# A change to a kernel

A Trainium2 kernel in raw Bass. Each change is traced through the code before it is run; then its result is given, and at the end why.

## The inputs

From the reference program:

~~~python
kernel_name = 'mk_flamingo_gated_d1_seqx_r8_7691e2'
~~~

The reference program's inputs, by name, type and shape:

~~~text
x: float32 [8, 56, 128]
ctx_1024: float32 [8, 1500, 128]
g_xattn: float32 [1]
g_ffn: float32 [1]
L0_xattn_w_q: float32 [128, 128]
L0_xattn_w_k: float32 [128, 128]
L0_xattn_w_v: float32 [128, 128]
L0_xattn_w_o: float32 [128, 128]
L0_ffn_gate_w: float32 [8, 128]
L0_ffn_gate_up_w: float32 [8, 1024, 128]
L0_ffn_down_w: float32 [8, 128, 512]
~~~

## The kernel

This version passes the check below. Parts that the changes do not touch are left out, as marked.

~~~python
from contextlib import ExitStack
import concourse.bass as bass
from concourse import mybir
B, TQ, D = 8, 56, 128
TK = 1500
H, HD = 16, 8
E, F = 8, 512
EPS = 1e-5
SCALE = HD ** -0.5
TOK = B * TQ
NR = 4
RT = TOK // NR
KT = -(-TK // 128)
LAST = TK - 128 * (KT - 1)
KPAD = 128 * KT
NCH = 3
CK = 512
PARTS = [(0, CK), (CK, TK - CK)]
G, GC = 4, 4 * TQ
NP, PC = 8, 2 * TQ
SC = H * TQ
VP = 17
VW = VP * (NP - 1) + 32
HP = NP // 2
MR = 96
KR = MR + 2 * HP
MOVES = 16 * 3
NU = 2 * B
RUN = 6
RUNS = KT // RUN
LAST_RUN = 4
LAST_RUNS = KT // LAST_RUN
DEN, NEXT_ROWS, LATER = 6, 13, 10
PV_ALL = RUNS * (NU - 2) + 2 * LAST_RUNS
FIRST_EXP = 3
FIRST_NORM = 3
UM = NCH * HP
AHEAD = 3
RING = UM + 3
RING0 = UM + AHEAD + 3
TAIL = 10
NB = 3
FT = F // 128
OWN = (NR - 1) * RT
COMB_MADE = 11
def chunk(n):
    return CK * n, min(CK, TK - CK * n)
def max_product(n, first):
    if first and n < HP:
        return n, 0
    if first:
        return (n - HP) // 2, 1 + (n - HP) % 2
    return n // NCH, n % NCH
def flamingo_block(nc, x, ctxT, g_attn, g_ffn, wqT, wkT, wvT, wo, gwT, guT, dnT, out):
    f32, f32r = mybir.dt.float32, mybir.dt.float32r
    ALU, ACT, AX = mybir.AluOpType, mybir.ActivationFunctionType, mybir.AxisListType
    with ExitStack() as stack:
        def sb(name, shape, dt=f32):
            return stack.enter_context(nc.sbuf_tensor(name, shape, dt))
        def pb(name, shape):
            return stack.enter_context(nc.psum_tensor(name, shape, f32))
        def sem(name):
            return stack.enter_context(nc.semaphore(name))
# ... lines 64 to 94 left out
        ident = sb("ident", [128, 128])
# ... lines 96 to 99 left out
        pair_mask = sb("pair_mask", [2 * HP, HP])
# ... lines 101 to 103 left out
        before = sb("before", [RT, E, E])
# ... lines 105 to 117 left out
        GATE, UP, DOWN = range(3)
# ... lines 119 to 145 left out
        ctx_begun = [sem("ctx_begun0"), sem("ctx_begun1")]
        ctx_loaded = [sem("ctx_loaded0"), sem("ctx_loaded1")]
        kx_begun = [sem("kx_begun0"), sem("kx_begun1")]
        kx_loaded = [[sem(f"kx_loaded{u}{g}") for g in range(2)] for u in range(4)]
        consts, mask_ready, select_all, cleared, pool_step = map(sem, ("consts", "mask_ready", "select_all", "cleared", "pool_step"))
        scratch_ready = sem("scratch_ready")
        var_ready, rstd_ready, xn_ready, xT_done, xT_saved = map(sem, ("var_ready", "rstd_ready", "xn_ready", "xT_done", "xT_saved"))
        q_done, q_high_saved, q_low_saved, q_full_saved, q_rest_saved = map(
            sem, ("q_done", "q_high_saved", "q_low_saved", "q_full_saved", "q_rest_saved"))
        k_done, k_saved, k_low_saved = map(sem, ("k_done", "k_saved", "k_low_saved"))
        v_done, v_saved = map(sem, ("v_done", "v_saved"))
        kx_ones, qx_ready = map(sem, ("kx_ones", "qx_ready"))
        blank_ready, ident_ready, rows_ready, heads_ready = map(sem, ("blank_ready", "ident_ready", "rows_ready", "heads_ready"))
        scores_done, exp_done, pv_done = map(sem, ("scores_done", "exp_done", "pv_done"))
        max_done, max_taken = map(sem, ("max_done", "max_taken"))
        nm_step = sem("nm_step")
        o_saved, o_norm_ready = map(sem, ("o_saved", "o_norm_ready"))
        ln_step, tanh_ready = map(sem, ("ln_step", "tanh_ready"))
        wo_done, x1_ready = map(sem, ("wo_done", "x1_ready"))
        logits_done, logits_exp, router_step, comb_ready = map(sem, ("logits_done", "logits_exp", "router_step", "comb_ready"))
        combT_done, combT_saved = map(sem, ("combT_done", "combT_saved"))
        select_ready, bc_done, xe_full, xe_high, xe_ready, x_split = map(sem, ("select_ready", "bc_done", "xe_full", "xe_high", "xe_ready", "x_split"))
        weights_high, weights_low, zeros_ready = map(sem, ("weights_high", "weights_low", "zeros_ready"))
        gate_done, up_done, gelu_ready, hact_full, hact_high, hact_ready, down_done = map(
            sem, ("gate_done", "up_done", "gelu_ready", "hact_full", "hact_high", "hact_ready", "down_done"))
        y_saved, yT_done, out_ready, stored = map(sem, ("y_saved", "yT_done", "out_ready", "stored"))
        block = stack.enter_context(nc.Block())
        def bc(ap, shape):
            return ap.to_broadcast(shape)
        def nxt(i, par, k):
            return i + (par + k) // 2, (par + k) % 2
        def batch(i, par):
            return 2 * i + par
        def unit(i, par, h):
            return 4 * i + 2 * par + h
        def ring(u, k):
            return RING0 + RING * u + k
        def ahead(i, par, h, k):
            i1, par1 = nxt(i, par, (h + k) // 2)
            return i1, par1, (h + k) % 2
        def counts(eng, *values):
            for v in values:
                if not isinstance(v, int):
                    eng.lower_val(v)
            return values
        def weights_of(kind, e):
            return [gu_sb[:, e, 0:F], gu_sb[:, e, F:2 * F], dn_sb[:, e, :, :].rearrange("p j d -> p (j d)")][kind]
        def block_diagonal(eng, b, par, h):
            src = q_parts[:, 2 * h:2 * h + 2, bass.ds(TQ * b, TQ)].bitcast(f32).unsqueeze(2)
            mask = head_mask[0:MR, :].unsqueeze(1).unsqueeze(3)
            return eng.tensor_tensor(qx[0:MR, par, 2 * h:2 * h + 2, :].rearrange("p g (h c) -> p g h c", h=4),
                                     bc(src, [MR, 2, 4, TQ]), bc(mask, [MR, 2, 4, TQ]), ALU.mult)
        def move_keys(eng, par, h, g, part, landed):
            start, size = part
            r = 32 * (2 * h + g)
            for row, src in ((0, k_high), (1, k_low), (2, k_high)):
                eng.dma_start(kx[32 * row:32 * row + 32, 2 * par + h, g, start:start + size].bitcast(f32),
                              src[r:r + 32, par, start:start + size].bitcast(f32)).then_inc(landed, 16)
        @block.sync
        def _(sp):
            def move_unit(par, h):
                for g in range(2):
                    move_keys(sp, par, h, g, (0, TK), kx_loaded[2 * par + h][g])
# ... lines 209 to 228 left out
            sp.dma_start(wo_sb[:, :, :], wo).then_inc(wo_loaded, 16)
            def body(i, par, ctx_next=True):
                b = batch(i, par)
                if ctx_next:
                    sp.wait_ge(v_done, NCH * (b + 2))
                    sp.dma_start(ctx_sb[:, 1 - par, 0:TK], ctxT[b + 3]).then_inc(ctx_loaded[1 - par], 16)
                sp.wait_ge(k_low_saved, NCH * (b + 3))
                sp.wait_ge(scores_done, KT * (2 * b + 1))
                move_unit(par, 0)
                sp.wait_ge(scores_done, KT * (2 * b + 2))
                move_unit(par, 1)
                load_expert(b)
            def load_expert(e):
                sp.dma_start(gu_sb[:, e, :], guT[:, e, :]).then_inc(ffn_loaded, 16)
                sp.dma_start(dn_sb[:, e, :, :], dnT[:, e, :, :]).then_inc(ffn_loaded, 16)
# ... lines 244 to 254 left out
        def _(pool):
            steps = [0]
            def serial(ins):
                steps[0] += 1
                ins.then_inc(pool_step, 1)
                pool.wait_ge(pool_step, steps[0])
# ... lines 261 to 277 left out
            def ones_rows(slot):
                nc.gpsimd.memset(kx[MR:128, slot, :, :].bitcast(f32), 1.0).then_inc(kx_ones, 1)
                pool.wait_ge(kx_ones, slot + 1)
            pool.wait_ge(xn_ready, NR)
            ones_rows(0)
# ... lines 283 to 293 left out
            def stage(b, par, h):
                block_diagonal(nc.gpsimd, b, par, h).then_inc(qx_ready, 1)
            def k_rest(b, par, n):
                start, size = chunk(n)
                pool.wait_ge(k_saved, 2 * (NCH * b + n + 1))
                nc.gpsimd.tensor_tensor(k_low[:, par, start:start + size], k_full[:, start:start + size],
                                        k_high[:, par, start:start + size].bitcast(f32), ALU.subtract
                                        ).then_inc(k_low_saved, 1)
# ... lines 302 to 316 left out
            k_rest(1, 1, 0)
            pool.wait_ge(nm_step, 3)
            k_rest(1, 1, 1)
            k_rest(1, 1, 2)
            pool.wait_ge(k_low_saved, 2 * NCH)
            ones_rows(2)
            ones_rows(3)
            def normalise(i, par, h, turn=RING + DEN):
                u = unit(i, par, h)
                half = "p (s c) -> p s c"
                pool.wait_ge(max_taken, ring(u, turn) + 1)
                nc.gpsimd.tensor_tensor(o_norm[:, i, 2 * h:2 * h + 2, par, :],
                                        o_sb[:, PC * h:PC * h + PC].rearrange(half, s=2),
                                        inv_den[:, PC * h:PC * h + PC].rearrange(half, s=2), ALU.mult
                                        ).then_inc(o_norm_ready, 1)
            def body(i, par):
                b = batch(i, par)
                pool.wait_ge(scores_done, KT * 2 * b + 1)
                stage(b + 1, 1 - par, 1)
                k_rest(b + 2, par, 0)
                pool.wait_ge(scores_done, KT * (2 * b + 1))
                stage(b + 2, par, 0)
                k_rest(b + 2, par, 1)
                k_rest(b + 2, par, 2)
                normalise(i, par, 0)
                normalise(i, par, 1)
            with pool.Fori(0, B // 2 - 1) as i:
                body(i, 0)
                body(i, 1)
            pool.wait_ge(scores_done, KT * (NU - 4) + 1)
            stage(B - 1, 1, 1)
            normalise(3, 0, 0)
            def weights_rest(kind, e, par, made):
                pool.wait_ge(weights_high, made)
                nc.gpsimd.tensor_tensor(weight_parts[:, kind, par, 1, :], weights_of(kind, e),
                                        weight_parts[:, kind, par, 0, :].bitcast(f32), ALU.subtract
                                        ).then_inc(weights_low, 1)
            def split_weights(kind, e, made):
                nc.gpsimd.tensor_copy(weight_parts[:, kind, e, 0, :], weights_of(kind, e)).then_inc(weights_high, 1)
                weights_rest(kind, e, e, made)
            def select(e, par):
                nc.gpsimd.tensor_copy(expert_now[:, par, :], expert_sel[:, e, :].bitcast(f32)).then_inc(select_ready, 1)
            pool.wait_ge(ffn_loaded, 16 * (1 + 2 * E))
            pool.wait_ge(scores_done, KT * (NU - 2))
            split_weights(GATE, 0, 1)
            normalise(3, 0, 1, RING + LAST_RUN)
            pool.wait_ge(nm_step, 3 * NU)
            split_weights(GATE, 1, 2)
            pool.wait_ge(var_ready, 2)
            nc.gpsimd.tensor_tensor(rstd[:, 0:NR - 1], var_eps[:, 0:NR - 1], minus_half[:, 0:NR - 1], ALU.pow
                                    ).then_inc(rstd_ready, 1)
            pool.wait_ge(xn_ready, 2 * NR - 1)
            split_weights(UP, 0, 3)
            split_weights(DOWN, 0, 4)
            normalise(3, 1, 0, TAIL + 1)
            pool.wait_ge(var_ready, 3)
            nc.gpsimd.tensor_tensor(rstd[:, NR - 1:NR], var_eps[:, NR - 1:NR], minus_half[:, NR - 1:NR], ALU.pow
                                    ).then_inc(rstd_ready, 1)
            pool.wait_ge(select_all, 1)
            weights_rest(GATE, 2, 0, 5)
            def expert(i, par):
                e = batch(i, par)
                pool.wait_ge(xe_ready, e + 1)
                select(e + 1, 1 - par)
                weights_rest(UP, e + 1, 1 - par, 3 * e + 6)
                weights_rest(GATE, e + 3, 1 - par, 3 * e + 7)
                pool.wait_ge(hact_ready, FT * e + 2)
                weights_rest(DOWN, e + 1, 1 - par, 3 * e + 8)
            def last_expert(i, par):
                e = batch(i, par)
                pool.wait_ge(xe_ready, e + 1)
                select(e + 1, 1 - par)
                weights_rest(UP, e + 1, 1 - par, e + 16)
# ... lines 390 to 396 left out
        def _(act):
# ... lines 398 to 401 left out
            nc.scalar.activation(scratch[:, :], scratch[:, :], ACT.Exp).then_inc(exp_done, FIRST_EXP)
            def k_copy(b, par, n, bank, whole=True):
                start, size = chunk(n)
                act.wait_ge(k_done, NCH * b + n + 1)
                nc.scalar.activation(k_high[:, par, start:start + size], bank[:, 0:size], ACT.Copy
                                     ).then_inc(k_saved, 1 if whole else 2)
                if whole:
                    nc.scalar.activation(k_full[:, start:start + size], bank[:, 0:size], ACT.Copy).then_inc(k_saved, 1)
            def keys_moved(i, par):
                for h in range(2):
                    for g in range(2):
                        act.wait_ge(kx_loaded[2 * par + h][g], MOVES * (i + 1))
            def v_copy(b, par, n):
                act.wait_ge(v_done, 3 * b + n + 1)
                dst = v_sb[:, par, 4 * n:4 * n + 4, 0:VP * NP].rearrange("k t (p c) -> k t p c", p=NP)[:, :, :, 0:16]
                src = misc_ps[:, :].rearrange("k (t p c) -> k t p c", t=4, p=NP)
                nc.scalar.activation(dst, src, ACT.Copy).then_inc(v_saved, 1)
            def exp_tile(i, par, h, t):
                act.wait_ge(scores_done, KT * unit(i, par, h) + t + 1)
                nc.scalar.activation(probs[:, (KT * h + t) % 8, :], score_ps[:, t % 3, 0:SC // 2],
                                     ACT.Exp, scale=SCALE).then_inc(exp_done, 1)
            def o_copy(i, par, h, attended=None):
                u = unit(i, par, h)
                act.wait_ge(o_norm_ready, u + FIRST_NORM - 1)
                act.wait_ge(pv_done, RUNS * (u + 1) if attended is None else attended)
                nc.scalar.activation(o_sb[:, PC * h:PC * h + PC], o_ps[:, PC * h:PC * h + PC], ACT.Copy
                                     ).then_inc(o_saved, 1)
            def q_copy(g):
                act.wait_ge(q_done, g + 1)
                nc.scalar.activation(q_parts[:, g, :], q_banks[g][0:MR, 0:TOK], ACT.Copy).then_inc(q_high_saved, 1)
# ... lines 432 to 451 left out
            def evacuate(i, par, h, c):
# ... lines 453 to 458 left out
                else:
# ... lines 460 to 462 left out
                    k_copy(b + 2, par, 2 if h else c // 2, misc_ps)
            def attention(i, par, h, jobs=(evacuate, evacuate, evacuate)):
                for t in range(RUN):
                    exp_tile(i, par, h, t)
                if jobs[0]:
                    jobs[0](i, par, h, 0)
                if jobs[1]:
                    jobs[1](i, par, h, 1)
                for t in range(RUN, KT):
                    exp_tile(i, par, h, t)
                if jobs[2]:
                    jobs[2](i, par, h, 2)
                o_copy(i, par, h)
            def last_values(i, par, h, c):
                v_copy(B - 1, 1, 1 + c)
            with act.Fori(0, B // 2 - 1) as i:
# ... lines 479 to 494 left out
            def weights_copy(kind, e, par):
                nc.scalar.activation(weight_parts[:, kind, par, 0, :], weights_of(kind, e), ACT.Copy).then_inc(weights_high, 1)
            def gelu(e, par, j, banks=gate_banks):
                act.wait_ge(gate_done, FT * e + j + 1)
                nc.scalar.activation(gelu_sb[:, par, j, :], banks[j % len(banks)][:, 0:TOK], ACT.Gelu).then_inc(gelu_ready, 1)
# ... lines 500 to 513 left out
            nc.scalar.activation(combT, max_ps[0:16, 1, 0:TOK], ACT.Copy).then_inc(combT_saved, 1)
            def expert(i, par, split_down=True, split_gate=True):
                e = batch(i, par)
                def hact_copy(j):
                    act.wait_ge(hact_full, FT * e + j + 1)
                    nc.scalar.activation(hact_parts[:, j, 0, :], hact[:, j, :], ACT.Copy).then_inc(hact_high, 1)
# ... lines 520 to 543 left out
        def _(dve):
            ln = [0]
            def layer_norm(src, turn, first, end, between=None):
                for r in range(first, end):
                    nc.vector.bn_stats(stats[:, r, :], src[:, r, :]).then_inc(ln_step, 1)
# ... lines 549 to 556 left out
                if between:
                    between()
                dve.wait_ge(rstd_ready, turn)
                for r in range(first, end):
                    nc.vector.tensor_scalar(xn[:, r, :], src[:, r, :], mean_var[:, r, 0:1], rstd[:, r:r + 1],
                                            ALU.subtract, ALU.mult).then_inc(xn_ready, 1)
            def attended(turn, first, end):
                for r in range(first, end):
                    dve.wait_ge(wo_done, r + 1)
                    nc.vector.scalar_tensor_tensor(x1[:, r, :], token_banks[r][0:RT, :], tanh_g[0:RT, 0:1],
                                                   x_sb[:, r, :], ALU.mult, ALU.add).then_inc(x1_ready, 1)
                dve.wait_ge(x1_ready, end)
                layer_norm(x1, turn, first, end)
            def k_rest(b, n, bank):
                start, size = chunk(n)
                dve.wait_ge(k_saved, 2 * (NCH * b + n + 1))
                nc.vector.tensor_tensor(k_low[:, 0, start:start + size], bank[:, 0:size],
                                        k_high[:, 0, start:start + size].bitcast(f32), ALU.subtract
                                        ).then_inc(k_low_saved, 1)
            def take_max(turn, bank, n, first=False, turns=1):
                p, c = max_product(n, first)
                size = chunk(c)[1]
                dve.wait_ge(max_done, turn + 1)
                nc.vector.reduce_max(part_max[:, p, c:c + 1], max_ps[0:PC, bank, 0:size],
                                     AX.X).then_inc(max_taken, turns)
            def negate_max(v, taken):
                dve.wait_ge(max_taken, taken)
                nc.vector.tensor_reduce(neg_max[:, :], part_max[:, :, :], AX.X, ALU.max, negate=True).then_inc(nm_step, 1)
                dve.wait_ge(nm_step, 3 * v + 1)
                nc.vector.tensor_copy(neg_max_parts[:, 0, :], neg_max[:, :]).then_inc(nm_step, 1)
                dve.wait_ge(nm_step, 3 * v + 2)
                nc.vector.tensor_tensor(neg_max_parts[:, 1, :], neg_max[:, :], neg_max_parts[:, 0, :].bitcast(f32),
                                        ALU.subtract).then_inc(nm_step, 1)
                dve.wait_ge(nm_step, 3 * v + 3)
            def max_rows(turn, bank, par, h, turns=1):
                dve.wait_ge(max_done, turn + 1)
                dst = qx[MR:KR, par, 2 * h:2 * h + 2, :].rearrange("r g (p c) -> r (g p) c", p=2)
                full = [2 * HP, HP, PC]
                nc.vector.tensor_tensor(dst, bc(max_ps[0:2 * HP, bank, 0:PC].unsqueeze(1), full),
                                        bc(pair_mask[:, :].unsqueeze(2), full), ALU.mult).then_inc(max_taken, turns)
            def invert(u, h, turn, bank):
                dve.wait_ge(o_norm_ready, u + FIRST_NORM - 1)
                dve.wait_ge(max_done, turn + 1)
                nc.vector.reciprocal(inv_den[:, PC * h:PC * h + PC], max_ps[:, bank, 0:PC]).then_inc(max_taken, 1)
            nc.vector.memset(blank, 0.0).then_inc(blank_ready, 1)
            nc.vector.memset(scratch[:, :], 0.0).then_inc(scratch_ready, 1)
            nc.vector.memset(ctx_sb[:, 0, TK:KPAD], 0.0).then_inc(o_norm_ready, 1)
            nc.vector.memset(ctx_sb[:, 1, TK:KPAD], 0.0).then_inc(o_norm_ready, FIRST_NORM - 1)
            nc.vector.memset(o_sb[:, PC:2 * PC], 1.0).then_inc(o_saved, 1)
            values = v_sb[:, :, :, 0:VP * NP].rearrange("k a t (p c) -> k (a t) p c", p=NP)
            nc.vector.memset(values[:, :, :, VP - 1:VP], 1.0).then_inc(cleared, 1)
            nc.vector.memset(v_sb[:, :, :, VP * NP:VW], 1.0).then_inc(cleared, 1)
            dve.wait_ge(x_loaded, 16)
            def copy_selectors():
                dve.wait_ge(heads_ready, 1)
                nc.vector.tensor_reduce(head_mask[:, :], head_mask3[:, :, :].rearrange("p g h -> p h g"), AX.X,
                                        ALU.add).then_inc(mask_ready, 1)
                dve.wait_ge(rows_ready, 1)
                nc.vector.tensor_copy(expert_sel[:, :, :], bc(row_mask[:, :].unsqueeze(2), [16, E, 128])).then_inc(select_all, 1)
            layer_norm(x_sb, 1, 0, NR, copy_selectors)
            def q_rest(g):
                dve.wait_ge(q_high_saved, g + 1)
                low = q_parts[64:MR, g, :]
                nc.vector.tensor_tensor(low, q_banks[g][64:MR, 0:TOK], low.bitcast(f32),
                                        ALU.subtract).then_inc(q_low_saved, 1)
# ... lines 622 to 624 left out
            q_rest(1)
            k_rest(0, 2, score_ps[:, 2, :])
            dve.wait_ge(mask_ready, 1)
            dve.wait_ge(q_low_saved, 2)
            block_diagonal(nc.vector, 0, 0, 0).then_inc(qx_ready, 1)
            for n in range(UM):
                take_max(n, n % 3, n, first=True)
            negate_max(0, UM)
            take_max(UM, 0, 0)
            take_max(UM + 1, 1, 1)
            max_rows(UM + 2, 2, 0, 0)
            for n in range(2, AHEAD):
                take_max(UM + 1 + n, (1 + n) % 3, n, turns=3 if n == AHEAD - 1 else 1)
            def attention(i, par, h):
                u = unit(i, par, h)
                for n in range(RUN):
                    take_max(ring(u, n), n % 3, AHEAD + n)
                invert(u - 1, 1 - h, ring(u, DEN), DEN % 3)
                for n in range(RUN + AHEAD, UM):
                    take_max(ring(u, n - 2), (n - 2) % 3, n)
                negate_max(u + 1, ring(u, LATER))
                for n in range(AHEAD):
                    take_max(ring(u, LATER + n), (LATER + n) % 3, n)
                max_rows(ring(u, NEXT_ROWS), NEXT_ROWS % 3, *ahead(i, par, h, 1)[1:], turns=2)
            def last_but_one(u):
                for n in range(LAST_RUN):
                    take_max(ring(u, n), n % 3, AHEAD + n)
                invert(u - 1, 1, ring(u, LAST_RUN), LAST_RUN % 3)
                for n in range(LAST_RUN + 1, TAIL):
                    take_max(ring(u, n), n % 3, AHEAD + n - 1)
                negate_max(u + 1, ring(u, TAIL))
                max_rows(ring(u, TAIL), TAIL % 3, 1, 1)
            with dve.Fori(0, B // 2 - 1) as i:
                attention(i, 0, 0)
                attention(i, 0, 1)
                attention(i, 1, 0)
                attention(i, 1, 1)
            attention(3, 0, 0)
            attention(3, 0, 1)
            last_but_one(NU - 2)
            dve.wait_ge(tanh_ready, 1)
            attended(2, 0, NR - 1)
            invert(NU - 2, 0, ring(NU - 2, TAIL + 1), (TAIL + 1) % 3)
            invert(NU - 1, 1, ring(NU - 2, TAIL + 2), (TAIL + 2) % 3)
            dve.wait_ge(max_taken, ring(NU - 2, TAIL + 2) + 1)
            nc.vector.tensor_tensor(o_norm[:, NR - 1, 2:4, 1, :], o_sb[:, PC:2 * PC].rearrange("p (s c) -> p s c", s=2),
                                    inv_den[:, PC:2 * PC].rearrange("p (s c) -> p s c", s=2), ALU.mult
                                    ).then_inc(o_norm_ready, 1)
            def x_rest(first, end, saved):
                dve.wait_ge(xT_saved, saved)
                nc.vector.tensor_tensor(x_low[:, first:end], xnT[:, first:end], x_high[:, first:end].bitcast(f32),
                                        ALU.subtract).then_inc(x_split, 1)
            nc.vector.memset(zeros.bitcast(f32), 0.0).then_inc(zeros_ready, 1)
            x_rest(0, OWN, 3)
# ... lines 679 to 681 left out
            def serial(ins):
                steps[0] += 1
                ins.then_inc(router_step, 1)
                dve.wait_ge(router_step, steps[0])
# ... lines 686 to 706 left out
            def x_expert_full(e, par):
                dve.wait_ge(bc_done, e + 1)
                nc.vector.tensor_tensor(x_expert, max_ps[:, par, 0:TOK], xnT[:, :], ALU.mult).then_inc(xe_full, 1)
            def x_expert_copy(e, par):
                dve.wait_ge(xe_full, e + 1)
                nc.vector.tensor_copy(x_expert_high[:, par, :], x_expert).then_inc(xe_high, 1)
            def x_expert_rest(e, par):
                dve.wait_ge(xe_high, e + 1)
                nc.vector.tensor_tensor(x_expert_low[:, par, :], x_expert, x_expert_high[:, par, :].bitcast(f32),
                                        ALU.subtract).then_inc(xe_ready, 1)
# ... lines 717 to 719 left out
            def expert(i, par):
                e = batch(i, par)
                def product(j):
                    gated, multiplied = counts(dve, FT * e + j + 1, FT * e + j + 1)
                    dve.wait_ge(gelu_ready, gated)
                    dve.wait_ge(up_done, multiplied)
                    nc.vector.tensor_tensor(hact[:, j, :], up_banks[j % NB][:, 0:TOK], gelu_sb[:, par, j, :],
                                            ALU.mult).then_inc(hact_full, 1)
                def rest(j):
                    dve.wait_ge(hact_high, FT * e + j + 1)
                    nc.vector.tensor_tensor(hact_parts[:, j, 1, :], hact[:, j, :],
                                            hact_parts[:, j, 0, :].bitcast(f32), ALU.subtract).then_inc(hact_ready, 1)
# ... lines 732 to 745 left out
            def late_product(e, j):
                dve.wait_ge(up_done, FT * e + j + 1)
                nc.vector.tensor_tensor(hact_late[e % 2][:, j, :], up_banks[j % NB][:, 0:TOK], gelu_sb[:, e % 2, j, :],
                                        ALU.mult).then_inc(hact_full, 1)
            dve.wait_ge(gelu_ready, FT * (E - 1))
            late_product(E - 2, 0)
# ... lines 752 to 760 left out
            for r in range(NR):
                dve.wait_ge(yT_done, r + 1)
                nc.vector.scalar_tensor_tensor(out_sb[:, r, :], out_banks[r][0:RT, 0:D], tanh_g[0:RT, 1:2],
                                               x1[:, r, :], ALU.mult, ALU.add).then_inc(out_ready, 1)
        @block.tensor
        def _(pe):
            def k_project(b, par, n, bank):
                start, size = chunk(n)
                nc.tensor.matmul(bank[:, 0:size], wk_sb[:, :], ctx_sb[:, par, start:start + size],
                                 start=True, stop=True).then_inc(k_done, 1)
            def v_project(par, n):
                for k in range(4):
                    t = 4 * n + k
                    last = nc.tensor.matmul(misc_ps[:, 128 * k:128 * k + 128], ctx_sb[:, par, 128 * t:128 * t + 128],
                                            wv_sb[:, :], start=True, stop=True)
                last.then_inc(v_done, 1)
            def scores(i, par, h, t, rows=0):
                if t == 0:
                    pe.wait_ge(max_taken, rows)
                    pe.wait_ge(kx_ones, 2 * par + h + 1)
                pe.wait_ge(exp_done, KT * unit(i, par, h) + t + FIRST_EXP - 2)
                m = 128 if t < KT - 1 else LAST
                for g in range(2):
                    last = nc.tensor.matmul(score_ps[0:m, t % 3, GC * g:GC * g + GC],
                                            kx[0:KR, 2 * par + h, g, 128 * t:128 * t + m],
                                            qx[0:KR, par, 2 * h + g, :], start=True, stop=True)
                last.then_inc(scores_done, 1)
            def next_bank(turn):
                pe.wait_ge(max_taken, turn - 2)
            def max_scores(i, par, h, n, turn, bank, first=False, turns=1):
                v, slot = unit(i, par, h), 2 * par + h
                p, c = max_product(n, first)
                start, size = chunk(c)
                if n == 0:
                    pe.wait_ge(qx_ready, v + 1)
                if not first and n % 6 == 0:
                    pe.wait_ge(kx_loaded[slot][n // 6], MOVES * (i + 1))
                if not first or n >= 3:
                    next_bank(turn)
                nc.tensor.matmul(max_ps[0:PC, bank, 0:size], qx[0:MR, par, 2 * h + p // 2, PC * (p % 2):PC * (p % 2) + PC],
                                 kx[0:MR, slot, p // 2, start:start + size], start=True, stop=True
                                 ).then_inc(max_done, turns)
            def attend(i, par, h, q, run=RUN):
                u = unit(i, par, h)
                if q == 0 and h == 0:
                    pe.wait_ge(v_saved, NCH * (batch(i, par) + 1))
                pe.wait_ge(exp_done, KT * u + run * (q + 1) + FIRST_EXP)
                for t in range(run * q, run * q + run):
                    m = 128 if t < KT - 1 else LAST
                    for j in range(HP):
                        p = HP * h + j
                        last = nc.tensor.matmul(o_ps[32 * j:32 * j + 32, PC * h:PC * h + PC],
                                                v_sb[0:m, par, t, VP * p:VP * p + 32],
                                                probs[0:m, (KT * h + t) % 8, PC * j:PC * j + PC],
                                                start=(t == 0), stop=(t == KT - 1), skip_group_check=True)
                last.then_inc(pv_done, 1)
            def transpose_max(v, turn, bank, turns=1):
                pe.wait_ge(nm_step, 3 * (v + 1))
                next_bank(turn)
                nc.tensor.matmul(max_ps[0:2 * HP, bank, 0:PC],
                                 neg_max_parts[:, :, :].bitcast(f32).rearrange("t a p -> t (a p)"),
                                 ident[0:PC, 0:PC], start=True, stop=True).then_inc(max_done, turns)
            def denominators(u, h, turn, bank):
                pe.wait_ge(o_saved, u + 2)
                next_bank(turn)
                nc.tensor.matmul(max_ps[:, bank, 0:PC], den_sel[:, :], o_sb[:, PC * h:PC * h + PC], start=True, stop=True
                                 ).then_inc(max_done, 1)
            def project(i, par, h, c):
                b = batch(i, par)
                if h == 0 and c == 0:
                    pe.wait_ge(ctx_loaded[par], 16 * (i + 2))
                    pe.wait_ge(v_saved, NCH * (b + 1) + 1)
# ... lines 833 to 842 left out
                else:
                    pe.wait_ge(v_saved, NCH * (b + 2))
                    v_project(par, 0)
            def last_values(i, par, h, c):
                if c < 2:
                    pe.wait_ge(v_saved, NCH * (B - 1) + 1 + c)
                    v_project(1, 1 + c)
# ... lines 850 to 865 left out
            def q_project(g):
                nc.tensor.matmul(q_banks[g][0:MR, 0:TOK], wq_sb[:, g, :], xnT[:, :], start=True, stop=True
                                 ).then_inc(q_done, 1)
# ... lines 869 to 876 left out
            for n in range(UM):
# ... lines 878 to 882 left out
                if n in (2, 4, 6):
                    if n == 2:
                        pe.wait_ge(q_full_saved, 2)
                    else:
                        pe.wait_ge(v_saved, n // 2 - 1)
                    v_project(0, n // 2 - 1)
                if n in (8, 10, 11):
                    if n == 8:
                        pe.wait_ge(ctx_loaded[1], 16)
                        pe.wait_ge(k_low_saved, NCH)
                    k_project(1, 1, (n - 7) // 2, score_ps[:, (n - 7) // 2, :])
            max_scores(0, 0, 1, 0, UM, 0)
            max_scores(0, 0, 1, 1, UM + 1, 1)
            pe.wait_ge(v_saved, NCH)
            v_project(1, 0)
            transpose_max(0, UM + 2, 2)
            for n in range(2, AHEAD):
                max_scores(0, 0, 1, n, UM + 1 + n, (1 + n) % 3, turns=3 if n == AHEAD - 1 else 1)
            pe.wait_ge(k_saved, 4 * NCH)
            pe.wait_ge(consts, 1)
            def attention(i, par, h, rows, job=project):
                u = unit(i, par, h)
                u1, u2 = ahead(i, par, h, 1), ahead(i, par, h, 2)
                for t in range(RUN):
                    max_scores(*u1, AHEAD + t, ring(u, t), t % 3)
                    scores(i, par, h, t, rows)
                job(i, par, h, 0)
                denominators(u - 1, 1 - h, ring(u, DEN), DEN % 3)
                attend(i, par, h, 0)
                job(i, par, h, 1)
                for n in range(RUN + AHEAD, UM):
                    max_scores(*u1, n, ring(u, n - 2), (n - 2) % 3)
                    scores(i, par, h, n - AHEAD)
                for n in range(AHEAD):
                    max_scores(*u2, n, ring(u, LATER + n), (LATER + n) % 3)
                    scores(i, par, h, KT - AHEAD + n)
                job(i, par, h, 2)
                transpose_max(u + 1, ring(u, NEXT_ROWS), NEXT_ROWS % 3, turns=2)
                attend(i, par, h, 1)
            def project_out(r, normalised):
                pe.wait_ge(o_norm_ready, normalised)
                for n in range(4):
                    last = nc.tensor.matmul(token_banks[r][0:RT, :], o_norm[:, r, n, :, :].rearrange("p b c -> p (b c)"),
                                            wo_sb[:, n, :], start=(n == 0), stop=(n == 3))
                last.then_inc(wo_done, 1)
            def project_row(i, par, h, c):
                project_out(c, FIRST_NORM + 4 * (c + 1))
            def transpose_tokens(first, end, ready):
                for r in range(first, end):
                    pe.wait_ge(xn_ready, ready + r + 1)
                    last = nc.tensor.matmul(xT_ps[:, RT * r:RT * r + RT], xn[:, r, :], ident[0:RT, 0:RT],
                                            start=True, stop=True)
                last.then_inc(xT_done, 1)
            def rows_of(i, par, h):
                return ring(unit(i, par, h) - 1, NEXT_ROWS + 1)
            with pe.Fori(0, B // 2 - 1) as i:
                for par in range(2):
                    for h in range(2):
                        attention(i, par, h, rows_of(i, par, h))
            attention(3, 0, 0, rows_of(3, 0, 0), last_values)
            pe.wait_ge(v_saved, NCH * B)
            pe.wait_ge(wo_loaded, 16)
            attention(3, 0, 1, rows_of(3, 0, 1), project_row)
            def last_scores(h, first, end):
                for t in range(first, end):
                    scores(3, 1, h, t, rows_of(3, 1, 0) if h == 0 else ring(NU - 2, TAIL) + 1)
            def last_max(n, turn):
                max_scores(3, 1, 1, n, ring(NU - 2, turn), turn % 3)
            def keep_warm(times):
                for _ in range(times):
                    nc.tensor.matmul(o_ps[:, 0:128], den_sel[:, :], den_sel[:, :], start=True, stop=True)
            for t in range(LAST_RUN):
                last_max(AHEAD + t, t)
                last_scores(0, t, t + 1)
            denominators(NU - 3, 1, ring(NU - 2, LAST_RUN), LAST_RUN % 3)
            for t in range(4, 7):
                last_max(AHEAD + t, t + 1)
                last_scores(0, t, t + 1)
            attend(3, 1, 0, 0, LAST_RUN)
            for t in range(7, 9):
                last_max(AHEAD + t, t + 1)
                last_scores(0, t, t + 1)
            last_scores(0, 9, 11)
            attend(3, 1, 0, 1, LAST_RUN)
            transpose_max(NU - 1, ring(NU - 2, TAIL), TAIL % 3)
            last_scores(0, 11, KT)
            last_scores(1, 0, 3)
            attend(3, 1, 0, 2, LAST_RUN)
            last_scores(1, 3, 6)
            denominators(NU - 2, 0, ring(NU - 2, TAIL + 1), (TAIL + 1) % 3)
            last_scores(1, 6, 7)
            attend(3, 1, 1, 0, LAST_RUN)
            last_scores(1, 7, 11)
            attend(3, 1, 1, 1, LAST_RUN)
            transpose_tokens(0, NR - 1, NR)
            last_scores(1, 11, KT)
            attend(3, 1, 1, 2, LAST_RUN)
            denominators(NU - 1, 1, ring(NU - 2, TAIL + 2), (TAIL + 2) % 3)
            def route(first, end):
                for r in range(first, end):
                    nc.tensor.matmul(max_ps[0:RT, 2, E * r:E * r + E], xnT[:, RT * r:RT * r + RT], gw_sb[:, :],
                                     start=True, stop=True).then_inc(logits_done, 1)
            keep_warm(2)
            pe.wait_ge(xT_saved, 2)
            pe.wait_ge(ffn_loaded, 16 * (1 + 2 * E))
            pe.wait_ge(max_taken, ring(NU - 2, TAIL + 1) + 1)
            route(0, NR - 1)
            project_out(NR - 1, FIRST_NORM + NU)
            keep_warm(9)
            transpose_tokens(NR - 1, NR, NR)
            keep_warm(2)
            pe.wait_ge(xT_saved, 4)
            route(NR - 1, NR)
            def product3(out, w_high, w_low, high, low, start=True, stop=True):
                nc.tensor.matmul(out, w_high, high, start=start, stop=False, skip_group_check=True)
                nc.tensor.matmul(out, w_high, low, start=False, stop=False, skip_group_check=True)
                return nc.tensor.matmul(out, w_low, high, start=False, stop=stop, skip_group_check=True)
            def parts(kind, par, j):
                return [weight_parts[:, kind, par, s, 128 * j:128 * j + 128] for s in range(2)]
            def gate(par, j, banks=gate_banks):
                product3(banks[j % len(banks)][:, 0:TOK], *parts(GATE, par, j), x_high, x_low).then_inc(gate_done, 1)
            def spread_weight(e, par):
                pe.wait_ge(select_ready, e)
                pe.wait_ge(combT_saved, 1)
                nc.tensor.matmul(max_ps[:, par, 0:TOK], expert_now[:, par, :], combT, start=True, stop=True
                                 ).then_inc(bc_done, 1)
            def spread_first():
                pe.wait_ge(router_step, COMB_MADE)
                for r in range(NR):
                    last = nc.tensor.matmul(max_ps[:, 0, RT * r:RT * r + RT], bc(comb[:, r, 0:1], [RT, 128]),
                                            ident[0:RT, 0:RT], start=True, stop=True)
                last.then_inc(bc_done, 1)
# ... lines 1015 to 1019 left out
            for j in range(FT):
                pe.wait_ge(gelu_ready, j + 1 if j < 2 else FT + j - 1)
                gate(1, j)
                if j == 1:
# ... lines 1024 to 1032 left out
            def up(e, par, j):
                if j >= NB:
                    pe.wait_ge(hact_full, FT * e + j - NB + 1)
                product3(up_banks[j % NB][:, 0:TOK], *parts(UP, par, j), x_expert_high[:, par, :],
                         x_expert_low[:, par, :]).then_inc(up_done, 1)
            def expert(i, par):
                e = batch(i, par)
                def next_gate(j):
                    pe.wait_ge(gelu_ready, FT * (e + 2) + j - 1)
                    gate(par, j)
                def down(j):
                    pe.wait_ge(hact_ready, FT * e + j + 1)
                    product3(o_ps[:, 0:TOK], *parts(DOWN, par, j), hact_parts[:, j, 0, :], hact_parts[:, j, 1, :],
                             start=False, stop=False).then_inc(down_done, 1)
# ... lines 1047 to 1064 left out
            def late_down(e, j):
                pe.wait_ge(hact_full, FT * e + j + 1)
                nc.tensor.matmul(o_ps[:, 0:TOK], dn_sb[:, e, j, :], hact_late[e % 2][:, j, :], start=False,
                                 stop=e == E - 1 and j == FT - 1, skip_group_check=True).then_inc(down_done, 1)
            for e in (E - 2, E - 1):
                pe.wait_ge(xe_ready, e + 1)
# ... lines 1071 to 1078 left out
            for r in range(NR):
                nc.tensor.matmul(out_banks[r][0:RT, 0:D], yT[:, RT * r:RT * r + RT], ident[:, :],
                                 start=True, stop=True).then_inc(yT_done, 1)
def kernel(x, ctx_1024, g_xattn, g_ffn, L0_xattn_w_q, L0_xattn_w_k, L0_xattn_w_v, L0_xattn_w_o,
           L0_ffn_gate_w, L0_ffn_gate_up_w, L0_ffn_down_w):
# ... lines 1084 to 1086 left out
    layout = np.ascontiguousarray
    def heads_apart(rows):
        blocks = np.zeros((4, 32, 4, D), np.float32)
        for s in range(2):
            for i in range(2):
                for j in range(4):
                    h = 2 * (4 * s + j) + i
                    blocks[j, HD * i:HD * i + HD, 2 * s + i] = rows[HD * h:HD * h + HD]
        return blocks.reshape(128, 4, D)
    arrays = {
# ... lines 1097 to 1100 left out
        "wqT": layout(np.tile(np.asarray(L0_xattn_w_q).T.reshape(D, G, 1, 32), (1, 1, 3, 1)).reshape(D, G, MR)),
# ... lines 1102 to 1110 left out
    args = [nc.dram_tensor(f"in_{n}", a.shape, f32, kind="ExternalInput").ap() for n, a in arrays.items()]
    result = nc.dram_tensor("out_0", (RT, NR, D), f32, kind="ExternalOutput").ap()
# ... lines 1113 to 1116 left out
~~~

## The check

Each version is built for the chip and then run in the instruction-level simulator with its race detector on. The run must end, and the outputs must be finite and agree with the reference within bounds. A version can fail by a data race, a semaphore race, a deadlock, NaN or inf, wrong values, a read of memory that it has not written, or a refusal by the build. The simulator fills memory that was never written with NaN and refuses most reads of bytes that still belong to an earlier tile.

## Change 1, to the kernel above

~~~diff
--- before.py
+++ after.py
@@ -30,14 +30,14 @@
 RUNS = KT // RUN
 LAST_RUN = 4
 LAST_RUNS = KT // LAST_RUN
-DEN, NEXT_ROWS, LATER = 6, 13, 10
+DEN, LATER, ROWS_BANK = 6, 10, 1
 PV_ALL = RUNS * (NU - 2) + 2 * LAST_RUNS
 FIRST_EXP = 3
 FIRST_NORM = 3
 UM = NCH * HP
 AHEAD = 3
 RING = UM + 3
-RING0 = UM + AHEAD + 3
+RING0 = UM + AHEAD
 TAIL = 10
 NB = 3
 FT = F // 128
@@ -158,7 +158,8 @@
         blank_ready, ident_ready, rows_ready, heads_ready = map(sem, ("blank_ready", "ident_ready", "rows_ready", "heads_ready"))
         scores_done, exp_done, pv_done = map(sem, ("scores_done", "exp_done", "pv_done"))
         max_done, max_taken = map(sem, ("max_done", "max_taken"))
-        nm_step = sem("nm_step")
+        nm_step, rows_made = map(sem, ("nm_step", "rows_made"))
+        rows_done = sem("rows_done")
         o_saved, o_norm_ready = map(sem, ("o_saved", "o_norm_ready"))
         ln_step, tanh_ready = map(sem, ("ln_step", "tanh_ready"))
         wo_done, x1_ready = map(sem, ("wo_done", "x1_ready"))
@@ -588,12 +589,12 @@
                 nc.vector.tensor_tensor(neg_max_parts[:, 1, :], neg_max[:, :], neg_max_parts[:, 0, :].bitcast(f32),
                                         ALU.subtract).then_inc(nm_step, 1)
                 dve.wait_ge(nm_step, 3 * v + 3)
-            def max_rows(turn, bank, par, h, turns=1):
-                dve.wait_ge(max_done, turn + 1)
+            def max_rows(v, bank, par, h):
+                dve.wait_ge(rows_done, v + 1)
                 dst = qx[MR:KR, par, 2 * h:2 * h + 2, :].rearrange("r g (p c) -> r (g p) c", p=2)
                 full = [2 * HP, HP, PC]
                 nc.vector.tensor_tensor(dst, bc(max_ps[0:2 * HP, bank, 0:PC].unsqueeze(1), full),
-                                        bc(pair_mask[:, :].unsqueeze(2), full), ALU.mult).then_inc(max_taken, turns)
+                                        bc(pair_mask[:, :].unsqueeze(2), full), ALU.mult).then_inc(rows_made, 1)
             def invert(u, h, turn, bank):
                 dve.wait_ge(o_norm_ready, u + FIRST_NORM - 1)
                 dve.wait_ge(max_done, turn + 1)
@@ -631,10 +632,9 @@
                 take_max(n, n % 3, n, first=True)
             negate_max(0, UM)
             take_max(UM, 0, 0)
+            max_rows(0, 2, 0, 0)
             take_max(UM + 1, 1, 1)
-            max_rows(UM + 2, 2, 0, 0)
-            for n in range(2, AHEAD):
-                take_max(UM + 1 + n, (1 + n) % 3, n, turns=3 if n == AHEAD - 1 else 1)
+            take_max(UM + 2, 2, 2)
             def attention(i, par, h):
                 u = unit(i, par, h)
                 for n in range(RUN):
@@ -644,8 +644,8 @@
                     take_max(ring(u, n - 2), (n - 2) % 3, n)
                 negate_max(u + 1, ring(u, LATER))
                 for n in range(AHEAD):
-                    take_max(ring(u, LATER + n), (LATER + n) % 3, n)
-                max_rows(ring(u, NEXT_ROWS), NEXT_ROWS % 3, *ahead(i, par, h, 1)[1:], turns=2)
+                    take_max(ring(u, LATER + n), (LATER + n) % 3, n, turns=3 if n == AHEAD - 1 else 1)
+                max_rows(u + 1, ROWS_BANK, *ahead(i, par, h, 1)[1:])
             def last_but_one(u):
                 for n in range(LAST_RUN):
                     take_max(ring(u, n), n % 3, AHEAD + n)
@@ -653,7 +653,7 @@
                 for n in range(LAST_RUN + 1, TAIL):
                     take_max(ring(u, n), n % 3, AHEAD + n - 1)
                 negate_max(u + 1, ring(u, TAIL))
-                max_rows(ring(u, TAIL), TAIL % 3, 1, 1)
+                max_rows(u + 1, TAIL % 3, 1, 1)
             with dve.Fori(0, B // 2 - 1) as i:
                 attention(i, 0, 0)
                 attention(i, 0, 1)
@@ -774,10 +774,11 @@
                     last = nc.tensor.matmul(misc_ps[:, 128 * k:128 * k + 128], ctx_sb[:, par, 128 * t:128 * t + 128],
                                             wv_sb[:, :], start=True, stop=True)
                 last.then_inc(v_done, 1)
-            def scores(i, par, h, t, rows=0):
-                if t == 0:
-                    pe.wait_ge(max_taken, rows)
-                    pe.wait_ge(kx_ones, 2 * par + h + 1)
+            def begin(i, par, h):
+                pe.wait_ge(rows_made, unit(i, par, h) + 1)
+                if par == 0 and h == 1:
+                    pe.wait_ge(kx_ones, 4)
+            def scores(i, par, h, t):
                 pe.wait_ge(exp_done, KT * unit(i, par, h) + t + FIRST_EXP - 2)
                 m = 128 if t < KT - 1 else LAST
                 for g in range(2):
@@ -814,12 +815,12 @@
                                                 probs[0:m, (KT * h + t) % 8, PC * j:PC * j + PC],
                                                 start=(t == 0), stop=(t == KT - 1), skip_group_check=True)
                 last.then_inc(pv_done, 1)
-            def transpose_max(v, turn, bank, turns=1):
+            def transpose_max(v, turn, bank):
                 pe.wait_ge(nm_step, 3 * (v + 1))
                 next_bank(turn)
                 nc.tensor.matmul(max_ps[0:2 * HP, bank, 0:PC],
                                  neg_max_parts[:, :, :].bitcast(f32).rearrange("t a p -> t (a p)"),
-                                 ident[0:PC, 0:PC], start=True, stop=True).then_inc(max_done, turns)
+                                 ident[0:PC, 0:PC], start=True, stop=True).then_inc(rows_done, 1)
             def denominators(u, h, turn, bank):
                 pe.wait_ge(o_saved, u + 2)
                 next_bank(turn)
@@ -893,19 +894,23 @@
                     k_project(1, 1, (n - 7) // 2, score_ps[:, (n - 7) // 2, :])
             max_scores(0, 0, 1, 0, UM, 0)
             max_scores(0, 0, 1, 1, UM + 1, 1)
+            transpose_max(0, UM + 2, 2)
             pe.wait_ge(v_saved, NCH)
             v_project(1, 0)
-            transpose_max(0, UM + 2, 2)
-            for n in range(2, AHEAD):
-                max_scores(0, 0, 1, n, UM + 1 + n, (1 + n) % 3, turns=3 if n == AHEAD - 1 else 1)
+            pe.wait_ge(rows_made, 1)
+            max_scores(0, 0, 1, 2, UM + 2, 2)
+            pe.wait_ge(kx_ones, 1)
             pe.wait_ge(k_saved, 4 * NCH)
             pe.wait_ge(consts, 1)
-            def attention(i, par, h, rows, job=project):
+            def attention(i, par, h, job=project):
                 u = unit(i, par, h)
                 u1, u2 = ahead(i, par, h, 1), ahead(i, par, h, 2)
-                for t in range(RUN):
+                begin(i, par, h)
+                for t in range(RUN - 1):
                     max_scores(*u1, AHEAD + t, ring(u, t), t % 3)
-                    scores(i, par, h, t, rows)
+                    scores(i, par, h, t)
+                scores(i, par, h, RUN - 1)
+                max_scores(*u1, AHEAD + RUN - 1, ring(u, RUN - 1), (RUN - 1) % 3)
                 job(i, par, h, 0)
                 denominators(u - 1, 1 - h, ring(u, DEN), DEN % 3)
                 attend(i, par, h, 0)
@@ -913,11 +918,13 @@
                 for n in range(RUN + AHEAD, UM):
                     max_scores(*u1, n, ring(u, n - 2), (n - 2) % 3)
                     scores(i, par, h, n - AHEAD)
-                for n in range(AHEAD):
+                for n in range(AHEAD - 1):
                     max_scores(*u2, n, ring(u, LATER + n), (LATER + n) % 3)
                     scores(i, par, h, KT - AHEAD + n)
+                scores(i, par, h, KT - 1)
+                max_scores(*u2, AHEAD - 1, ring(u, LATER + AHEAD - 1), (LATER + AHEAD - 1) % 3, turns=3)
                 job(i, par, h, 2)
-                transpose_max(u + 1, ring(u, NEXT_ROWS), NEXT_ROWS % 3, turns=2)
+                transpose_max(u + 1, ring(u, LATER + AHEAD), ROWS_BANK)
                 attend(i, par, h, 1)
             def project_out(r, normalised):
                 pe.wait_ge(o_norm_ready, normalised)
@@ -933,19 +940,19 @@
                     last = nc.tensor.matmul(xT_ps[:, RT * r:RT * r + RT], xn[:, r, :], ident[0:RT, 0:RT],
                                             start=True, stop=True)
                 last.then_inc(xT_done, 1)
-            def rows_of(i, par, h):
-                return ring(unit(i, par, h) - 1, NEXT_ROWS + 1)
             with pe.Fori(0, B // 2 - 1) as i:
                 for par in range(2):
                     for h in range(2):
-                        attention(i, par, h, rows_of(i, par, h))
-            attention(3, 0, 0, rows_of(3, 0, 0), last_values)
+                        attention(i, par, h)
+            attention(3, 0, 0, last_values)
             pe.wait_ge(v_saved, NCH * B)
             pe.wait_ge(wo_loaded, 16)
-            attention(3, 0, 1, rows_of(3, 0, 1), project_row)
+            attention(3, 0, 1, project_row)
             def last_scores(h, first, end):
                 for t in range(first, end):
-                    scores(3, 1, h, t, rows_of(3, 1, 0) if h == 0 else ring(NU - 2, TAIL) + 1)
+                    if t == 0:
+                        begin(3, 1, h)
+                    scores(3, 1, h, t)
             def last_max(n, turn):
                 max_scores(3, 1, 1, n, ring(NU - 2, turn), turn % 3)
             def keep_warm(times):
~~~

### Trace

1. The hunks in order.
 - Constants: `NEXT_ROWS` goes, `ROWS_BANK = 1` comes. With UM = 12, AHEAD = 3 and RING = 15, `RING0` drops from 18 to 15.
 - Semaphores: `rows_made` and `rows_done` are added.
 - `max_rows` waits on `rows_done` and increments `rows_made`; it no longer touches `max_done` or `max_taken`.
 - DVE prelude: rows of unit 0 are made between turns 12 and 13, and turn 14 in bank 2 takes product 2.
 - DVE `attention`: the last LATER take counts 3, then `max_rows(u + 1, ROWS_BANK, ...)`.
 - `last_but_one`: `max_rows(u + 1, TAIL % 3, 1, 1)`.
 - PE: `begin` replaces the waits at t == 0, and `transpose_max` increments `rows_done` by 1.
 - PE prelude and `attention` are reordered, and `last_scores` is changed to match.

2. Does the prelude reach `RING0`? The old total was 12 + 1 + 1 + 1 (rows) + 3 = 18. The start of the loop's body at lines 878 to 882 is left out, but those totals fix it at 12 turns. The new total is 12 + 1 + 1 + 1 = 15 for `max_done` (turns 12, 13, 14) and also for `max_taken`. Both equal `RING0`.

3. Is bank 2 safe in the prelude? `transpose_max(0, UM + 2, 2)` waits `nm_step` 3 and `max_taken` 12, so turn 11, the last user of bank 2, has been read. `max_rows` waits `rows_done` 1. PE then waits `rows_made` 1 before product 2 overwrites bank 2. DVE takes turn 12, makes the rows, then takes 13 and 14. PE issues 12, 13 and the transpose without needing take 13, since `next_bank(13)` needs 11 and `next_bank(14)` needs 12. No cycle forms, and the bank is ordered by `rows_made`.

4. Does an ordinary unit still advance 15? Turns are 0..5, DEN = 6, 7..9, and 10..12, thirteen in all. The last counts 3 on PE (`turns=3` in `max_scores`) and 3 on DVE (`turns=3 if n == AHEAD - 1 else 1`), giving 15. Unit 0 starts at 15, unit 1 at 30, unit 7 at 120, unit 14 at 225.

5. Can bank 1 be overwritten around the rows? `transpose_max(u + 1, ring(u, 13), 1)` waits `max_taken >= ring(u, 11)`, so turn 10, in bank 1, is taken. For u = 0 that is 26, reached when turn 25 is taken. The next user of bank 1 is turn ring(u+1, 1), issued after `begin` waits `rows_made >= u + 2`. Turn ring(u+1, 0) uses bank 0 and waits `ring(u, 13)`, a value crossed only by the +3 of the take of turn 12, which was itself the bank 0 reader. Bank 1 is closed by `begin`.

6. Are the rows in qx ordered against the scores? `max_rows` writes `qx[MR:KR, ...]` after `rows_done`; in `attention` that transpose follows all scores of unit u on PE. The Trainium skill's TensorE page says matmuls start and complete in program order, so earlier readers of that qx slot are finished. The new scores follow `rows_made`. Counts run v = 0 in the prelude, 1..14 from units 0..13, and 15 from `last_but_one`, matching `begin` thresholds 1..16.

7. Do the ones rows of kx still have a producer? `pe.wait_ge(kx_ones, 1)` precedes unit 0, and `pe.wait_ge(kx_ones, 4)` precedes unit 1 and covers later slots. Pool reaches `ones_rows(3)` after `k_rest(1, 1, ...)`, `nm_step` 3 and `k_low_saved` 6. None of the printed waits there needs a score of unit 1.

8. Does swapping a score and a max product at t = 5 and at t = 11 matter? They use different PSUM tensors, `score_ps` and `max_ps`, each with its own wait. DVE takes keep their turn order. The swap closes there.

9. Is the tail counted consistently? At unit 14, `ring(14, 0)` = 225. PE issues max turns 0..3, denominators at turn 4, then turns 5..9. Thus `max_done` = 225 + 10 = 235. DVE takes 4, inverts 1, takes 5 (`range(LAST_RUN + 1, TAIL)`), so `max_taken` = 235. `negate_max(15, ring(14, 10))` waits 235 and passes.

10. Next comes `transpose_max(NU - 1, ring(NU - 2, TAIL), TAIL % 3)`. It formerly incremented `max_done` by its default of 1, to ring(14, 11). It now ends in `.then_inc(rows_done, 1)`, so `max_done` stays 235. Likewise `max_rows(u + 1, TAIL % 3, 1, 1)` leaves `max_taken` at 235. Ordinary units replaced their two lost counts through `turns=3`; `last_max` passes no turns, so nothing replaces this one.

11. Following the two remaining turns: `denominators(NU - 2, 0, ring(NU - 2, TAIL + 1), ...)` waits `max_taken >= 234`, runs, and makes `max_done` 236. DVE `invert(NU - 2, 0, ring(NU - 2, TAIL + 1), 2)` waits `max_done >= 236 + 1 = 237`. It can be released only by the second denominators.

12. Does PE get there? `transpose_tokens(0, NR - 1, NR)` needs `xn_ready` from `attended(2, 0, NR - 1)`, which DVE runs before `invert`, so it is met. `denominators(NU - 1, 1, ring(14, 12), 0)` needs `max_taken >= 235`, met, and `o_saved >= 17`. The final `o_copy` supplies that with `o_norm_ready >= 17`, which is 3 initial counts plus units 0..13. PE therefore issues it and `max_done` becomes 237.

13. The first tail invert then runs, bringing `max_taken` to 236. The second, `invert(NU - 1, 1, ring(NU - 2, TAIL + 2), ...)`, first waits `o_norm_ready >= 15 + 2`, already met, and then `max_done >= 237 + 1 = 238`. No later printed line increments `max_done`: router, spread and expert products use `logits_done`, `bc_done` and others. DVE waits for ever.

14. Do other engines break this? PE `pe.wait_ge(max_taken, ring(NU - 2, TAIL + 1) + 1)` needs 237, but only 236 is reached. Pool `normalise(3, 1, 0, TAIL + 1)` waits for the same 237. All three engines are stuck, and the missing 237th `max_taken` can come only from the blocked DVE invert. Left-out parts of `evacuate`, `expert` and the like do not supply it: the old tail matched these constants exactly, and the change removed one increment on each semaphore.

15. Could a race be met before that? Tail bank 1 holds the rows after turn 7 was taken (`max_taken >= 233`). Bank 2 gets denominators after turn 8, bank 0 after turn 9. Each is ordered by `next_bank`. No earlier conflict was found in the prelude or the ring.

16. Weighing: the steady ring and the prelude are consistent. The tail is short by one on both `max_done` and `max_taken`, on every schedule. The forecast is a hang, with DVE waiting for `max_done` 238 at the last invert while PE and Pool wait for `max_taken` 237.

Verdict before the run: it deadlocks (chance of passing: 3 in 100).

### Result

The version deadlocked.

~~~text
DeadlockException: Deadlock detected!
simulate(): machine quiescent with 59 timeline(s) still parked — deadlock:
  core 0 I-1144: parked on SemWait { wait: SyncWait { sync_type: semaphore, id: 130, ant_name: Some("xT_done"), wait_mode: sem_ge_imm, wait_value: Some(3), wait_reg: None }, receive_overhead_ns: 8 }
  core 0 I-1865: parked on SemWait { wait: SyncWait { sync_type: semaphore, id: 151, ant_name: Some("max_done"), wait_mode: sem_ge_imm, wait_value: Some(238), wait_reg: None }, receive_overhead_ns: 7 }
[cut]
~~~

## Trying a fix

Steps 10 to 14 found this fault: the printed part parks one instruction on `max_done` 238, and `xT_done` 3 likely waits behind the stuck PE. The repair supplies one count on each of `max_done` and `max_taken` at turn 9, as ordinary units do, so every later constant stays valid.

~~~diff
--- before.py
+++ after.py
@@ -652,5 +652,5 @@
                 invert(u - 1, 1, ring(u, LAST_RUN), LAST_RUN % 3)
                 for n in range(LAST_RUN + 1, TAIL):
-                    take_max(ring(u, n), n % 3, AHEAD + n - 1)
+                    take_max(ring(u, n), n % 3, AHEAD + n - 1, turns=2 if n == TAIL - 1 else 1)
                 negate_max(u + 1, ring(u, TAIL))
                 max_rows(u + 1, TAIL % 3, 1, 1)
@@ -955,5 +955,5 @@
                     scores(3, 1, h, t)
             def last_max(n, turn):
-                max_scores(3, 1, 1, n, ring(NU - 2, turn), turn % 3)
+                max_scores(3, 1, 1, n, ring(NU - 2, turn), turn % 3, turns=2 if turn == TAIL - 1 else 1)
             def keep_warm(times):
                 for _ in range(times):
~~~

Turn 9 lifts both semaphores from 234 to 236, so the two denominators give `max_done` 237 and 238 and the inverts give `max_taken` 237 and 238. The early count could open a bank too soon, but turns 7, 8 and 9 are taken before banks 1, 2 and 0 are reused, and `rows_made` covers the rows. What remains is a fault after the tail that the deadlock hid, which is unlikely since the later counts equal the old ones. Chance of passing: 93 in 100.

The patched version passed the check.

The run confirms the cause: with the tail's missing count supplied, the check passes, and no second fault shows (the patched version was not run on a chip). The patch cures the fault. It adds no order and gives up no part of the change, since `rows_done` and `rows_made` still carry the rows. Lowering the tail's `TAIL + 1` and `TAIL + 2` turns by one in every wait, with the banks kept, is another place to mend.

## Why change 1 failed

The rule, that a wait above every increment the program makes never passes, follows from the code's arithmetic. Before the change the tail's `transpose_max` added one count to `max_done` and its `max_rows` added one to `max_taken`, which kept the later absolute thresholds in reach. A chip would hang too (not run): the Trainium skill's page on debugging hangs lists unsatisfiable semaphore waits as a cause.

The trace in hindsight. The forecast was right. Step 10 decided it, and steps 11 to 13 carried it to the parked wait on `max_done`. Step 2 rests on the left-out start of the first PE loop's body, fixed there by the totals 18 and 15. Step 14 infers that unseen lines do not supply the missing count on either counter; the parked wait confirms it for `max_done`, and the pass with one count restored on each agrees with it for both. The wait on `max_taken` is not in the printed part of the message, but the parked `xT_done` agrees with it. The patched version leaves the prelude and the steady ring of steps 2 to 8 unchanged and passed, so for the simulator those doubts close.

To carry over. When an event is moved off a shared turn counter onto its own semaphore, recount that counter through every special path, above all a hand-written tail, and compare each later absolute threshold with the new total.
